# Sixth looked-up table, table splitting shared between ScalarE and VectorE in borrowed gather space, and a last pair handled as two half tiles

A Trainium2 kernel in raw Bass, reviewed for correctness before it was run.

## The reference

~~~python
import numpy as np
import jax
import jax.numpy as jnp
def _softmax(x, axis=-1):
    return jax.nn.softmax(x, axis=axis)
def _gelu(x):
    return jax.nn.gelu(x, approximate=True)
def _silu(x):
    return jax.nn.silu(x)
def _sigmoid(x):
    return jax.nn.sigmoid(x)
def _layernorm(x, axis=-1, eps=1e-05):
    m = jnp.mean(x, axis=axis, keepdims=True)
    v = jnp.var(x, axis=axis, keepdims=True)
    return (x - m) / jnp.sqrt(v + eps)
def _scatter_add(tgt, idx, src, axis=0):
    return tgt.at[idx].add(src)
def _segment_sum(src, seg, n):
    return jax.ops.segment_sum(src, seg, n)
kernel_name = 'mk_dlrm_tower_d1_rec_r8_c88e78'
def setup_inputs(seed: int=0):
    np.random.seed(seed)
    _w = jnp.asarray
    def _rec_inputs():
        import jax
        import jax.numpy as jnp
        _tk = jax.random.key(seed)
        ids = jnp.stack([jax.random.randint(jax.random.fold_in(_tk, 200 + f), (2048,), 0, v, jnp.int32) for f, v in enumerate([1250, 1000, 125000, 1250, 1250, 1250, 12500, 1000, 12500, 12500, 1250, 1000, 12500, 1250, 1250, 1250, 1000, 1250, 1000, 1000, 12500, 1000, 1250, 1000, 1250, 1000])], axis=1)
        tbl_0 = 0.05 * jax.random.normal(jax.random.fold_in(_tk, 500 + 0), (1250, 128), jnp.float32)
        tbl_1 = 0.05 * jax.random.normal(jax.random.fold_in(_tk, 500 + 1), (1000, 128), jnp.float32)
        tbl_2 = 0.05 * jax.random.normal(jax.random.fold_in(_tk, 500 + 2), (125000, 128), jnp.float32)
        tbl_3 = 0.05 * jax.random.normal(jax.random.fold_in(_tk, 500 + 3), (1250, 128), jnp.float32)
        tbl_4 = 0.05 * jax.random.normal(jax.random.fold_in(_tk, 500 + 4), (1250, 128), jnp.float32)
        tbl_5 = 0.05 * jax.random.normal(jax.random.fold_in(_tk, 500 + 5), (1250, 128), jnp.float32)
        tbl_6 = 0.05 * jax.random.normal(jax.random.fold_in(_tk, 500 + 6), (12500, 128), jnp.float32)
        tbl_7 = 0.05 * jax.random.normal(jax.random.fold_in(_tk, 500 + 7), (1000, 128), jnp.float32)
        tbl_8 = 0.05 * jax.random.normal(jax.random.fold_in(_tk, 500 + 8), (12500, 128), jnp.float32)
        tbl_9 = 0.05 * jax.random.normal(jax.random.fold_in(_tk, 500 + 9), (12500, 128), jnp.float32)
        tbl_10 = 0.05 * jax.random.normal(jax.random.fold_in(_tk, 500 + 10), (1250, 128), jnp.float32)
        tbl_11 = 0.05 * jax.random.normal(jax.random.fold_in(_tk, 500 + 11), (1000, 128), jnp.float32)
        tbl_12 = 0.05 * jax.random.normal(jax.random.fold_in(_tk, 500 + 12), (12500, 128), jnp.float32)
        tbl_13 = 0.05 * jax.random.normal(jax.random.fold_in(_tk, 500 + 13), (1250, 128), jnp.float32)
        tbl_14 = 0.05 * jax.random.normal(jax.random.fold_in(_tk, 500 + 14), (1250, 128), jnp.float32)
        tbl_15 = 0.05 * jax.random.normal(jax.random.fold_in(_tk, 500 + 15), (1250, 128), jnp.float32)
        tbl_16 = 0.05 * jax.random.normal(jax.random.fold_in(_tk, 500 + 16), (1000, 128), jnp.float32)
        tbl_17 = 0.05 * jax.random.normal(jax.random.fold_in(_tk, 500 + 17), (1250, 128), jnp.float32)
        tbl_18 = 0.05 * jax.random.normal(jax.random.fold_in(_tk, 500 + 18), (1000, 128), jnp.float32)
        tbl_19 = 0.05 * jax.random.normal(jax.random.fold_in(_tk, 500 + 19), (1000, 128), jnp.float32)
        tbl_20 = 0.05 * jax.random.normal(jax.random.fold_in(_tk, 500 + 20), (12500, 128), jnp.float32)
        tbl_21 = 0.05 * jax.random.normal(jax.random.fold_in(_tk, 500 + 21), (1000, 128), jnp.float32)
        tbl_22 = 0.05 * jax.random.normal(jax.random.fold_in(_tk, 500 + 22), (1250, 128), jnp.float32)
        tbl_23 = 0.05 * jax.random.normal(jax.random.fold_in(_tk, 500 + 23), (1000, 128), jnp.float32)
        tbl_24 = 0.05 * jax.random.normal(jax.random.fold_in(_tk, 500 + 24), (1250, 128), jnp.float32)
        tbl_25 = 0.05 * jax.random.normal(jax.random.fold_in(_tk, 500 + 25), (1000, 128), jnp.float32)
        _rk = jax.random.fold_in(_tk, 7)
        r_bottom_output = -0.000520686 + 1.00062 * jax.random.normal(jax.random.fold_in(_rk, 101), (2048, 128), jnp.float32)
        W_top1 = 0.0456912 * jax.random.normal(jax.random.fold_in(_tk, 801), (479, 512), jnp.float32)
        W_top2 = 0.0441942 * jax.random.normal(jax.random.fold_in(_tk, 802), (512, 256), jnp.float32)
        W_top3 = 0.0625 * jax.random.normal(jax.random.fold_in(_tk, 803), (256, 1), jnp.float32)
        b_top1 = jnp.zeros((512,), jnp.float32)
        b_top2 = jnp.zeros((256,), jnp.float32)
        return (r_bottom_output, ids, tbl_0, tbl_1, tbl_2, tbl_3, tbl_4, tbl_5, tbl_6, tbl_7, tbl_8, tbl_9, tbl_10, tbl_11, tbl_12, tbl_13, tbl_14, tbl_15, tbl_16, tbl_17, tbl_18, tbl_19, tbl_20, tbl_21, tbl_22, tbl_23, tbl_24, tbl_25, W_top1, b_top1, W_top2, b_top2, W_top3)
    r_bottom_output, ids, tbl_0, tbl_1, tbl_2, tbl_3, tbl_4, tbl_5, tbl_6, tbl_7, tbl_8, tbl_9, tbl_10, tbl_11, tbl_12, tbl_13, tbl_14, tbl_15, tbl_16, tbl_17, tbl_18, tbl_19, tbl_20, tbl_21, tbl_22, tbl_23, tbl_24, tbl_25, W_top1, b_top1, W_top2, b_top2, W_top3 = _rec_inputs()
    def _L0_rec_setup():
        import jax, jax.numpy as jnp
        import numpy as np
        NUM_FEATURES = 27
        _TRIU_I, _TRIU_J = np.triu_indices(NUM_FEATURES, k=1)
        key = jax.random.key(seed)
        k1, k2 = jax.random.split(key)
        bottom_output = jax.random.normal(k1, (2048, 128), dtype=jnp.float32)
        embeddings = jax.random.normal(k2, (2048, 26, 128), dtype=jnp.float32)
        return {'bottom_output': bottom_output, 'embeddings': embeddings}
    _L0_rec_all = _L0_rec_setup()
    _L0_rec_in = {k: v for k, v in _L0_rec_all.items() if k in ()}
    del _L0_rec_all
    return {'r_bottom_output': r_bottom_output, 'ids': ids, 'tbl_0': tbl_0, 'tbl_1': tbl_1, 'tbl_2': tbl_2, 'tbl_3': tbl_3, 'tbl_4': tbl_4, 'tbl_5': tbl_5, 'tbl_6': tbl_6, 'tbl_7': tbl_7, 'tbl_8': tbl_8, 'tbl_9': tbl_9, 'tbl_10': tbl_10, 'tbl_11': tbl_11, 'tbl_12': tbl_12, 'tbl_13': tbl_13, 'tbl_14': tbl_14, 'tbl_15': tbl_15, 'tbl_16': tbl_16, 'tbl_17': tbl_17, 'tbl_18': tbl_18, 'tbl_19': tbl_19, 'tbl_20': tbl_20, 'tbl_21': tbl_21, 'tbl_22': tbl_22, 'tbl_23': tbl_23, 'tbl_24': tbl_24, 'tbl_25': tbl_25, 'W_top1': W_top1, 'b_top1': b_top1, 'W_top2': W_top2, 'b_top2': b_top2, 'W_top3': W_top3}
def reference(r_bottom_output, ids, tbl_0, tbl_1, tbl_2, tbl_3, tbl_4, tbl_5, tbl_6, tbl_7, tbl_8, tbl_9, tbl_10, tbl_11, tbl_12, tbl_13, tbl_14, tbl_15, tbl_16, tbl_17, tbl_18, tbl_19, tbl_20, tbl_21, tbl_22, tbl_23, tbl_24, tbl_25, W_top1, b_top1, W_top2, b_top2, W_top3):
    import jax
    import jax.numpy as jnp
    def _L0_rec_ref(bottom_output, embeddings):
        import jax, jax.numpy as jnp
        import numpy as np
        NUM_FEATURES = 27
        _TRIU_I, _TRIU_J = np.triu_indices(NUM_FEATURES, k=1)
        all_emb = jnp.concatenate([bottom_output[:, None, :], embeddings], axis=1)
        gram = jnp.einsum('bfd,bgd->bfg', all_emb, all_emb)
        return gram[:, _TRIU_I, _TRIU_J]
    e = jnp.stack([tbl_0[ids[:, 0]], tbl_1[ids[:, 1]], tbl_2[ids[:, 2]], tbl_3[ids[:, 3]], tbl_4[ids[:, 4]], tbl_5[ids[:, 5]], tbl_6[ids[:, 6]], tbl_7[ids[:, 7]], tbl_8[ids[:, 8]], tbl_9[ids[:, 9]], tbl_10[ids[:, 10]], tbl_11[ids[:, 11]], tbl_12[ids[:, 12]], tbl_13[ids[:, 13]], tbl_14[ids[:, 14]], tbl_15[ids[:, 15]], tbl_16[ids[:, 16]], tbl_17[ids[:, 17]], tbl_18[ids[:, 18]], tbl_19[ids[:, 19]], tbl_20[ids[:, 20]], tbl_21[ids[:, 21]], tbl_22[ids[:, 22]], tbl_23[ids[:, 23]], tbl_24[ids[:, 24]], tbl_25[ids[:, 25]]], axis=1)
    z = _L0_rec_ref(r_bottom_output, e)
    z = z.reshape(z.shape[0], -1)
    h = jnp.concatenate([z, r_bottom_output], axis=1)
    h = jnp.maximum(h @ W_top1 + b_top1, 0.0)
    h = jnp.maximum(h @ W_top2 + b_top2, 0.0)
    y = h @ W_top3
    return y
_drawn_inputs = setup_inputs
def setup_inputs(seed=0):
    import zlib
    import numpy as np
    out = dict(_drawn_inputs(seed))
    spreads = {'b_top1': (0.0, 0.1), 'b_top2': (0.0, 0.1)}
    factors = {}
    for name, (base, spread) in spreads.items():
        noise = np.random.default_rng([zlib.crc32(name.encode()), seed]).standard_normal(out[name].shape)
        drawn = base * np.exp(spread * noise) if base else spread * noise
        out[name] = jnp.asarray(drawn.astype(out[name].dtype))
    for name, factor in factors.items():
        out[name] = (out[name] * factor).astype(out[name].dtype)
    return out
~~~

## The kernel before

This version passed the check below.

~~~python
from contextlib import ExitStack
import numpy as np
import concourse.bass as bass
from concourse import mybir
ACT = mybir.ActivationFunctionType
ALU = mybir.AluOpType
F32 = mybir.dt.float32
BF16 = mybir.dt.bfloat16
I32 = mybir.dt.int32
P = 128
NUM_TABLES = 26
F = NUM_TABLES + 1
LOOKED_UP = (17, 20, 22, 24, 26)
GATHERED = [f for f in range(1, F) if f not in LOOKED_UP]
GROUP = 4
PARTS = 3
def evenly_spaced(features, most):
    runs = []
    for f in features:
        run = runs[-1] if runs else []
        if run and len(run) < most and (len(run) == 1 or f - run[-1] == run[-1] - run[-2]):
            run.append(f)
        else:
            runs.append([f])
    return runs
GROUPS = evenly_spaced(GATHERED, GROUP)
NG = len(GROUPS)
NL = len(LOOKED_UP)
QUAD = 32
NQUAD = P // QUAD
HALVES = 2
PER_QUAD = P // HALVES // NQUAD
PAIR = 2 * P
CHUNKS = 3
TRIPLES = []
ZROWS = 0
for t in range(0, F - 1, CHUNKS):
    TRIPLES.append((t, t + 1, ZROWS, F - 1 - t))
    ZROWS += F - 1 - t
assert ZROWS <= P
def tower(nc, bottomT, ids, ids_rows, tables, W1, b1, W2, b2, W3, out):
    B = bottomT.shape[1]
    TILES = B // P
    NPAIR_TILES = B // PAIR
    H1, H2 = W1.shape[1], W2.shape[1]
    M1, M2 = H1 // P, H2 // P
    chunk_rows = [ZROWS] * CHUNKS + [P]
    NPAIRS = F * (F - 1) // 2
    V = tables[LOOKED_UP[0] - 1].shape[0]
    VCHUNKS = -(-V // P)
    VROWS = V // VCHUNKS
    assert VROWS * VCHUNKS == V and all(tables[f - 1].shape[0] == V for f in LOOKED_UP)
    PACKED = 16 * len(TRIPLES)
    with ExitStack() as ctx:
        def sb(name, shape, dt=F32):
            return ctx.enter_context(nc.sbuf_tensor(name, shape, dt))
        def sem(name):
            return ctx.enter_context(nc.semaphore(name))
        identity = sb("identity", [P, P])
        ids_all = sb("ids_all", [P, TILES + 1, NUM_TABLES], I32)
        ids_now = [sb(f"ids_now{p}", [P, NUM_TABLES], I32) for p in range(2)]
        rows = [sb(f"rows{p}", [P, F, P]) for p in range(2)]
        embT = sb("embT", [P, PAIR, F])
        row_number_i = sb("row_number_i", [P, VCHUNKS], I32)
        row_number = sb("row_number", [P, VCHUNKS])
        ids_wide = sb("ids_wide", [P, NL, B], I32)
        onehot = [sb(f"onehot{b}", [P, VCHUNKS, PAIR], BF16) for b in range(2)]
        small = [sb(f"small{b}", [P, VCHUNKS, P]) for b in range(2)]
        parts = sb("parts", [P, NL, PARTS, VCHUNKS, P], BF16)
        bottom = sb("bottom", [P, B])
        gram = sb("gram", [F, F, PAIR])
        z = sb("z", [P, CHUNKS, PAIR])
        w1 = sb("w1", [P, CHUNKS + 1, H1])
        w2 = sb("w2", [P, M1, H2])
        w3 = sb("w3", [P, M2])
        bias1 = sb("bias1", [P, M1])
        bias2 = sb("bias2", [P, M2])
        h1 = sb("h1", [P, M1, PAIR])
        h2 = sb("h2", [P, M2, PAIR])
        y = sb("y", [1, PAIR])
        turned = [ctx.enter_context(nc.psum_tensor(f"turned{b}", [P, GROUP, P], F32)) for b in range(2)]
        gram_ps = [ctx.enter_context(nc.psum_tensor(f"gram_ps{h}", [P, PER_QUAD, F], F32)) for h in range(HALVES)]
        looked_ps = [ctx.enter_context(nc.psum_tensor(f"looked_ps{b}", [P, 512], F32)) for b in range(2)]
        mlp_ps = [ctx.enter_context(nc.psum_tensor(f"mlp_ps{b}", [P, 512], F32)) for b in range(2)]
        y_ps = mlp_ps[0][0:1, 0:PAIR]
        ids_loaded = sem("ids_loaded")
        bottom_loaded = sem("bottom_loaded")
        weights_loaded = sem("weights_loaded")
        identity_zero = sem("identity_zero")
        identity_ready = sem("identity_ready")
        pad_ready = sem("pad_ready")
        ids_staged = sem("ids_staged")
        tile_begun = sem("tile_begun")
        gathered = [[sem(f"gathered{p}_{g}") for g in range(NG)] for p in range(2)]
        group_turned = sem("group_turned")
        group_placed = sem("group_placed")
        bottom_placed = sem("bottom_placed")
        wide_loaded = sem("wide_loaded")
        numbers_made = sem("numbers_made")
        numbers_ready = sem("numbers_ready")
        small_loaded = [sem(f"small_loaded{b}") for b in range(2)]
        part_done = sem("part_done")
        onehot_built = sem("onehot_built")
        looked_up = sem("looked_up")
        lookup_placed = sem("lookup_placed")
        w1_zero = sem("w1_zero")
        gram_done = sem("gram_done")
        gram_moved = sem("gram_moved")
        z_packed = sem("z_packed")
        h1_done = sem("h1_done")
        h1_ready = sem("h1_ready")
        h2_done = sem("h2_done")
        h2_ready = sem("h2_ready")
        y_done = sem("y_done")
        y_ready = sem("y_ready")
        y_stored = sem("y_stored")
        WEIGHT_LOADS = F - 1 + 1 + 4
        PART_STEPS = 2 * PARTS - 1
        def uses_before(i, n):
            if n >= 2:
                return NL * i + n - 1
            return NL * i - (NL - n) % 2
        block = ctx.enter_context(nc.Block())
        @block.sync
        def _(sp):
            sp.dma_start(ids_all[:, 0:TILES, :], ids.rearrange("(t p) f -> p t f", p=P)).then_inc(ids_loaded, 16)
            sp.dma_start(bottom[:], bottomT).then_inc(bottom_loaded, 16)
            for n, f in enumerate(LOOKED_UP):
                sp.dma_start(ids_wide[:, n, :], ids_rows[n:n + 1, :].to_broadcast([P, B])).then_inc(wide_loaded, 16)
            sp.wait_ge(w1_zero, 1)
            w1_row = 0
            for f in range(F - 1):
                first_f, first_g, row, n = TRIPLES[f // CHUNKS]
                row += f + 1 - first_g
                n = F - 1 - f
                sp.dma_start(w1[row:row + n, f - first_f, :], W1[w1_row:w1_row + n, :]).then_inc(weights_loaded, 16)
                w1_row += n
            sp.dma_start(w1[:, CHUNKS, :], W1[NPAIRS:NPAIRS + P, :]).then_inc(weights_loaded, 16)
            def pack(i, first):
                if not first:
                    sp.wait_ge(h1_done, M1 * i)
                sp.wait_ge(gram_moved, 2 * HALVES * (i + 1))
                for f, g, row, n in TRIPLES:
                    sp.dma_start(z[row:row + n, :, :], gram[g:g + n, f:f + CHUNKS, :]).then_inc(z_packed, 16)
            pack(0, True)
            with sp.Fori(1, NPAIR_TILES) as i:
                pack(i, False)
        @block.gpsimd
        def _(pool):
            pool.memset(identity[:], 0.0).then_inc(identity_zero, 1)
            pool.wait_ge(identity_zero, 1)
            pool.affine_select(out=identity[:], in_=identity[:], compare_op=ALU.not_equal, fill=1.0, base=0,
                               pattern=[[-1, P]], channel_multiplier=1).then_inc(identity_ready, 1)
            pool.iota(row_number_i[:], pattern=[[VROWS, VCHUNKS]], base=0, channel_multiplier=1).then_inc(numbers_made, 1)
            def gather(i, p, first):
                if not first:
                    pool.wait_ge(group_turned, NG * (2 * i + p - 1))
                pool.wait_ge(ids_staged, 2 * i + p + 1)
                pool.sem_inc(tile_begun, 1)
                for g, features in enumerate(GROUPS):
                    for f in features:
                        pool.indirect_dma_start(
                            rows[p][:, f, :], None, tables[f - 1],
                            bass.IndirectOffsetOnAxis(ap=ids_now[p][:, f - 1:f], axis=0),
                        ).then_inc(gathered[p][g], 16)
            for p in range(2):
                gather(0, p, True)
            with pool.Fori(1, NPAIR_TILES) as i:
                for p in range(2):
                    gather(i, p, False)
        @block.tensor
        def _(pe):
            def look_up(i, first):
                for n in range(NL):
                    pe.wait_ge(onehot_built, NL * i + n + 1)
                    if not (first and n < 2):
                        pe.wait_ge(lookup_placed, uses_before(i, n))
                    for c in range(VCHUNKS):
                        for part in range(PARTS):
                            mm = pe.matmul(looked_ps[n % 2][:, 0:PAIR], parts[0:VROWS, n, part, c, :],
                                           onehot[n % 2][0:VROWS, c, :], start=(c == 0 and part == 0),
                                           stop=(c == VCHUNKS - 1 and part == PARTS - 1))
                    mm.then_inc(looked_up, 1)
            def turn(i, p, first):
                for g, features in enumerate(GROUPS):
                    b = (NG * p + g) % 2
                    pe.wait_ge(gathered[p][g], 16 * len(features) * (i + 1))
                    if not (first and NG * p + g < 2):
                        pe.wait_ge(group_placed, NG * (2 * i + p) + g - 1)
                    for k, f in enumerate(features):
                        mm = pe.transpose(turned[b][:, k, :], rows[p][:, f, :], identity[:])
                    mm.then_inc(group_turned, 1)
            def grams(i, p, first):
                pe.wait_ge(group_placed, NG * (2 * i + p + 1))
                pe.wait_ge(bottom_placed, i + 1)
                pe.wait_ge(lookup_placed, NL * (i + 1))
                for h in range(HALVES):
                    if not (first and p == 0):
                        pe.wait_ge(gram_moved, HALVES * (2 * i + p - 1) + h + 1)
                    for q in range(PER_QUAD):
                        for c in range(NQUAD):
                            e = embT[:, P * p + (h * NQUAD + c) * PER_QUAD + q, :]
                            mm = pe.matmul(gram_ps[h][QUAD * c:QUAD * c + F, q, :], e, e, start=True, stop=True)
                    mm.then_inc(gram_done, 1)
            def mlp(j, first):
                pe.wait_ge(z_packed, PACKED * (j + 1))
                for m in range(M1):
                    if m == 0 and not first:
                        pe.wait_ge(y_ready, j)
                    if m >= 2:
                        pe.wait_ge(h1_ready, M1 * j + m - 1)
                    for k, n in enumerate(chunk_rows):
                        x = z[0:n, k, :] if k < CHUNKS else bottom[:, bass.ds(PAIR * j, PAIR)]
                        mm = pe.matmul(mlp_ps[m % 2][:, 0:PAIR], w1[0:n, k, P * m:P * m + P], x,
                                       start=(k == 0), stop=(k == CHUNKS))
                    mm.then_inc(h1_done, 1)
                for m in range(M2):
                    for k in range(M1):
                        if m == 0:
                            pe.wait_ge(h1_ready, M1 * j + max(k + 1, M1 - 1))
                        mm = pe.matmul(mlp_ps[m % 2][:, 0:PAIR], w2[:, k, P * m:P * m + P], h1[:, k, :],
                                       start=(k == 0), stop=(k == M1 - 1))
                    mm.then_inc(h2_done, 1)
                for k in range(M2):
                    pe.wait_ge(h2_ready, M2 * j + k + 1)
                    mm = pe.matmul(y_ps, w3[:, k:k + 1], h2[:, k, :], start=(k == 0), stop=(k == M2 - 1))
                mm.then_inc(y_done, 1)
            pe.wait_ge(identity_ready, 1)
            pe.wait_ge(part_done, PART_STEPS * NL)
            look_up(0, True)
            for p in range(2):
                turn(0, p, True)
                grams(0, p, True)
            pe.wait_ge(weights_loaded, 16 * WEIGHT_LOADS)
            pe.wait_ge(bottom_loaded, 16)
            look_up(1, False)
            turn(1, 0, False)
            grams(1, 0, False)
            mlp(0, True)
            turn(1, 1, False)
            grams(1, 1, False)
            with pe.Fori(2, NPAIR_TILES) as i:
                look_up(i, False)
                turn(i, 0, False)
                grams(i, 0, False)
                mlp(i - 1, False)
                turn(i, 1, False)
                grams(i, 1, False)
            mlp(NPAIR_TILES - 1, False)
        @block.vector
        def _(dve):
            def stage_ids(t, slot):
                dve.tensor_copy(ids_now[slot][:], ids_all[:, bass.ds(t, 1), :].rearrange("p a f -> p (a f)")).then_inc(ids_staged, 1)
            def build_onehots(i, first):
                for n in range(NL):
                    if not (first and n < 2):
                        dve.wait_ge(looked_up, uses_before(i, n))
                    for c in range(VCHUNKS):
                        ins = dve.tensor_scalar(onehot[n % 2][:, c, :], ids_wide[:, n, bass.ds(PAIR * i, PAIR)],
                                                row_number[:, c:c + 1], None, ALU.is_equal)
                    ins.then_inc(onehot_built, 1)
            def place_bottom(i, first):
                if not first:
                    dve.wait_ge(gram_done, 2 * HALVES * i)
                dve.tensor_copy(embT[:, :, 0], bottom[:, bass.ds(PAIR * i, PAIR)]).then_inc(bottom_placed, 1)
            def place(i, p, first):
                if not first:
                    dve.wait_ge(gram_done, HALVES * (2 * i + p - 1))
                for g, features in enumerate(GROUPS):
                    n = len(features)
                    step = features[1] - features[0] if n > 1 else 1
                    dve.wait_ge(group_turned, NG * (2 * i + p) + g + 1)
                    dve.tensor_copy(embT[:, P * p:P * p + P, features[0]:features[-1] + 1:step],
                                    turned[(NG * p + g) % 2][:, 0:n, :].rearrange("p f s -> p s f"),
                                    ).then_inc(group_placed, 1)
            dve.memset(ids_all[:, TILES, :], 0).then_inc(pad_ready, 1)
            dve.wait_ge(ids_loaded, 16)
            stage_ids(0, 0)
            dve.memset(w1[:], 0.0).then_inc(w1_zero, 1)
            dve.wait_ge(pad_ready, 1)
            stage_ids(1, 1)
            dve.wait_ge(numbers_made, 1)
            dve.tensor_copy(row_number[:], row_number_i[:]).then_inc(numbers_ready, 1)
            for n in range(NL):
                x = small[n % 2][0:VROWS]
                dve.wait_ge(small_loaded[n % 2], 16 * (n // 2 + 1))
                for part in range(PARTS):
                    dve.tensor_copy(parts[0:VROWS, n, part], x).then_inc(part_done, 1)
                    if part < PARTS - 1:
                        dve.wait_ge(part_done, PART_STEPS * n + 2 * part + 1)
                        dve.tensor_tensor(x, x, parts[0:VROWS, n, part], ALU.subtract).then_inc(part_done, 1)
                        dve.wait_ge(part_done, PART_STEPS * n + 2 * part + 2)
            dve.wait_ge(numbers_ready, 1)
            dve.wait_ge(wide_loaded, 16 * NL)
            build_onehots(0, True)
            dve.wait_ge(bottom_loaded, 16)
            place_bottom(0, True)
            place(0, 0, True)
            stage_ids(2, 0)
            place(0, 1, True)
            with dve.Fori(1, NPAIR_TILES) as i:
                stage_ids(2 * i + 1, 1)
                build_onehots(i, False)
                place_bottom(i, False)
                place(i, 0, False)
                stage_ids(2 * i + 2, 0)
                place(i, 1, False)
        @block.scalar
        def _(act):
            for n, f in enumerate(LOOKED_UP):
                if n >= 2:
                    act.wait_ge(part_done, PART_STEPS * (n - 1))
                act.dma_start(small[n % 2][0:VROWS], tables[f - 1].rearrange("(c p) d -> p c d", p=VROWS)
                              ).then_inc(small_loaded[n % 2], 16)
            act.dma_start(w2[:], W2.rearrange("(k p) n -> p k n", p=P)).then_inc(weights_loaded, 16)
            for tile, dram in ((w3, W3), (bias1, b1), (bias2, b2)):
                act.dma_start(tile[:], dram).then_inc(weights_loaded, 16)
            def move_gram(i, p, first):
                if p == 0 and not first:
                    act.wait_ge(z_packed, PACKED * i)
                for h in range(HALVES):
                    act.wait_ge(gram_done, HALVES * (2 * i + p) + h + 1)
                    for c in range(NQUAD):
                        s = P * p + (h * NQUAD + c) * PER_QUAD
                        ins = act.copy(gram[:, :, s:s + PER_QUAD],
                                       gram_ps[h][QUAD * c:QUAD * c + F, :, :].rearrange("f s g -> f g s"))
                    ins.then_inc(gram_moved, 1)
            def place_lookups(i, first):
                if not first:
                    act.wait_ge(gram_done, 2 * HALVES * i)
                for n, f in enumerate(LOOKED_UP):
                    act.wait_ge(looked_up, NL * i + n + 1)
                    act.copy(embT[:, :, f], looked_ps[n % 2][:, 0:PAIR]).then_inc(lookup_placed, 1)
            def mlp(j, first):
                for m in range(M1):
                    act.wait_ge(h1_done, M1 * j + m + 1)
                    if m == 0 and not first:
                        act.wait_ge(h2_done, M2 * j)
                    act.activation(h1[:, m, :], mlp_ps[m % 2][:, 0:PAIR], ACT.Relu, bias=bias1[:, m:m + 1]).then_inc(h1_ready, 1)
                for m in range(M2):
                    act.wait_ge(h2_done, M2 * j + m + 1)
                    if m == 0 and not first:
                        act.wait_ge(y_done, j)
                    act.activation(h2[:, m, :], mlp_ps[m % 2][:, 0:PAIR], ACT.Relu, bias=bias2[:, m:m + 1]).then_inc(h2_ready, 1)
                act.wait_ge(y_done, j + 1)
                if not first:
                    act.wait_ge(y_stored, 16 * j)
                act.copy(y[:], y_ps).then_inc(y_ready, 1)
                act.wait_ge(y_ready, j + 1)
                act.dma_start(out[:, bass.ds(PAIR * j, PAIR)], y[:]).then_inc(y_stored, 16)
            place_lookups(0, True)
            for p in range(2):
                move_gram(0, p, True)
            act.wait_ge(weights_loaded, 16 * WEIGHT_LOADS)
            place_lookups(1, False)
            move_gram(1, 0, False)
            mlp(0, True)
            move_gram(1, 1, False)
            with act.Fori(2, NPAIR_TILES) as i:
                place_lookups(i, False)
                move_gram(i, 0, False)
                mlp(i - 1, False)
                move_gram(i, 1, False)
            mlp(NPAIR_TILES - 1, False)
            act.wait_ge(y_stored, 16 * NPAIR_TILES)
def kernel(**inputs):
    import concourse.bacc as bacc
    from concourse.bass_utils import run_bass_kernel_spmd
    nc = bacc.Bacc("TRN2", target_bir_lowering=False, num_devices=1)
    arrays = {}
    def dram(name, a):
        arrays[name] = np.ascontiguousarray(a)
        return nc.dram_tensor(name, arrays[name].shape, mybir.dt.from_np(arrays[name].dtype), kind="ExternalInput").ap()
    bottomT = dram("bottomT", np.asarray(inputs["r_bottom_output"]).T)
    ids = dram("ids", inputs["ids"])
    ids_rows = dram("ids_rows", np.asarray(inputs["ids"]).T[[f - 1 for f in LOOKED_UP]])
    tables = [dram(f"tbl_{n}", inputs[f"tbl_{n}"]) for n in range(NUM_TABLES)]
    W1 = dram("W1", inputs["W_top1"])
    b1 = dram("b1", np.asarray(inputs["b_top1"]).reshape(-1, P).T)
    W2 = dram("W2", inputs["W_top2"])
    b2 = dram("b2", np.asarray(inputs["b_top2"]).reshape(-1, P).T)
    W3 = dram("W3", np.asarray(inputs["W_top3"]).reshape(-1, P).T)
    B = arrays["ids"].shape[0]
    out = nc.dram_tensor("out", (1, B), F32, kind="ExternalOutput").ap()
    tower(nc, bottomT, ids, ids_rows, tables, W1, b1, W2, b2, W3, out)
    r = run_bass_kernel_spmd(nc, [arrays], core_ids=[0])
    return np.asarray(r.results[0]["out"]).reshape(B, 1)
~~~

## The change

The change moves feature 12 from the gathers to the one-hot lookup, making six looked-up tables. To fit in SBUF and start sooner, it stages the small tables in `rows[1]`. ScalarE makes the bf16 casts, VectorE makes the residuals and interleaves the first one-hots, and TensorE starts each lookup once that table's parts exist. The id broadcast is split so the first pair's ids arrive early. The last pair goes through packing and the MLP as two 128-column halves, which shortens the tail.

~~~diff
--- before.py
+++ after.py
@@ -9,9 +9,9 @@
 I32 = mybir.dt.int32
 P = 128
 NUM_TABLES = 26
 F = NUM_TABLES + 1
-LOOKED_UP = (17, 20, 22, 24, 26)
+LOOKED_UP = (12, 17, 20, 22, 24, 26)
 GATHERED = [f for f in range(1, F) if f not in LOOKED_UP]
 GROUP = 4
 PARTS = 3
 def evenly_spaced(features, most):
@@ -64,9 +64,10 @@
         row_number_i = sb("row_number_i", [P, VCHUNKS], I32)
         row_number = sb("row_number", [P, VCHUNKS])
         ids_wide = sb("ids_wide", [P, NL, B], I32)
         onehot = [sb(f"onehot{b}", [P, VCHUNKS, PAIR], BF16) for b in range(2)]
-        small = [sb(f"small{b}", [P, VCHUNKS, P]) for b in range(2)]
+        SLOTS = F // VCHUNKS
+        small = [rows[1][0:VROWS, VCHUNKS * b:VCHUNKS * (b + 1), :] for b in range(SLOTS)]
         parts = sb("parts", [P, NL, PARTS, VCHUNKS, P], BF16)
         bottom = sb("bottom", [P, B])
         gram = sb("gram", [F, F, PAIR])
         z = sb("z", [P, CHUNKS, PAIR])
@@ -95,12 +96,14 @@
         group_turned = sem("group_turned")
         group_placed = sem("group_placed")
         bottom_placed = sem("bottom_placed")
         wide_loaded = sem("wide_loaded")
+        rest_loaded = sem("rest_loaded")
         numbers_made = sem("numbers_made")
         numbers_ready = sem("numbers_ready")
-        small_loaded = [sem(f"small_loaded{b}") for b in range(2)]
-        part_done = sem("part_done")
+        small_loaded = [sem(f"small_loaded{b}") for b in range(SLOTS)]
+        part_cast = sem("part_cast")
+        rest_left = sem("rest_left")
         onehot_built = sem("onehot_built")
         looked_up = sem("looked_up")
         lookup_placed = sem("lookup_placed")
         w1_zero = sem("w1_zero")
@@ -114,9 +117,9 @@
         y_done = sem("y_done")
         y_ready = sem("y_ready")
         y_stored = sem("y_stored")
         WEIGHT_LOADS = F - 1 + 1 + 4
-        PART_STEPS = 2 * PARTS - 1
+        LAST = NPAIR_TILES - 1
         def uses_before(i, n):
             if n >= 2:
                 return NL * i + n - 1
             return NL * i - (NL - n) % 2
@@ -125,9 +128,11 @@
         def _(sp):
             sp.dma_start(ids_all[:, 0:TILES, :], ids.rearrange("(t p) f -> p t f", p=P)).then_inc(ids_loaded, 16)
             sp.dma_start(bottom[:], bottomT).then_inc(bottom_loaded, 16)
             for n, f in enumerate(LOOKED_UP):
-                sp.dma_start(ids_wide[:, n, :], ids_rows[n:n + 1, :].to_broadcast([P, B])).then_inc(wide_loaded, 16)
+                sp.dma_start(ids_wide[:, n, 0:PAIR], ids_rows[n:n + 1, 0:PAIR].to_broadcast([P, PAIR])).then_inc(wide_loaded, 16)
+            for n in range(NL):
+                sp.dma_start(ids_wide[:, n, PAIR:B], ids_rows[n:n + 1, PAIR:B].to_broadcast([P, B - PAIR])).then_inc(rest_loaded, 16)
             sp.wait_ge(w1_zero, 1)
             w1_row = 0
             for f in range(F - 1):
                 first_f, first_g, row, n = TRIPLES[f // CHUNKS]
@@ -135,25 +140,30 @@
                 n = F - 1 - f
                 sp.dma_start(w1[row:row + n, f - first_f, :], W1[w1_row:w1_row + n, :]).then_inc(weights_loaded, 16)
                 w1_row += n
             sp.dma_start(w1[:, CHUNKS, :], W1[NPAIRS:NPAIRS + P, :]).then_inc(weights_loaded, 16)
-            def pack(i, first):
-                if not first:
-                    sp.wait_ge(h1_done, M1 * i)
-                sp.wait_ge(gram_moved, 2 * HALVES * (i + 1))
+            def pack(b, moved, at=0, width=PAIR, first=False):
+                if not first:
+                    sp.wait_ge(h1_done, M1 * b)
+                sp.wait_ge(gram_moved, HALVES * moved)
                 for f, g, row, n in TRIPLES:
-                    sp.dma_start(z[row:row + n, :, :], gram[g:g + n, f:f + CHUNKS, :]).then_inc(z_packed, 16)
-            pack(0, True)
-            with sp.Fori(1, NPAIR_TILES) as i:
-                pack(i, False)
+                    sp.dma_start(z[row:row + n, :, at:at + width],
+                                 gram[g:g + n, f:f + CHUNKS, at:at + width]).then_inc(z_packed, 16)
+            pack(0, 2, first=True)
+            with sp.Fori(1, LAST) as i:
+                pack(i, 2 * i + 2)
+            pack(LAST, TILES - 1, 0, P)
+            pack(LAST + 1, TILES, P, P)
         @block.gpsimd
         def _(pool):
             pool.memset(identity[:], 0.0).then_inc(identity_zero, 1)
             pool.wait_ge(identity_zero, 1)
             pool.affine_select(out=identity[:], in_=identity[:], compare_op=ALU.not_equal, fill=1.0, base=0,
                                pattern=[[-1, P]], channel_multiplier=1).then_inc(identity_ready, 1)
             pool.iota(row_number_i[:], pattern=[[VROWS, VCHUNKS]], base=0, channel_multiplier=1).then_inc(numbers_made, 1)
             def gather(i, p, first):
+                if first and p == 1:
+                    pool.wait_ge(part_cast, PARTS * NL)
                 if not first:
                     pool.wait_ge(group_turned, NG * (2 * i + p - 1))
                 pool.wait_ge(ids_staged, 2 * i + p + 1)
                 pool.sem_inc(tile_begun, 1)
@@ -171,8 +181,10 @@
         @block.tensor
         def _(pe):
             def look_up(i, first):
                 for n in range(NL):
+                    if first:
+                        pe.wait_ge(part_cast, PARTS * (n + 1))
                     pe.wait_ge(onehot_built, NL * i + n + 1)
                     if not (first and n < 2):
                         pe.wait_ge(lookup_placed, uses_before(i, n))
                     for c in range(VCHUNKS):
@@ -201,33 +213,32 @@
                         for c in range(NQUAD):
                             e = embT[:, P * p + (h * NQUAD + c) * PER_QUAD + q, :]
                             mm = pe.matmul(gram_ps[h][QUAD * c:QUAD * c + F, q, :], e, e, start=True, stop=True)
                     mm.then_inc(gram_done, 1)
-            def mlp(j, first):
+            def mlp(j, column, width=PAIR, at=0, first=False):
                 pe.wait_ge(z_packed, PACKED * (j + 1))
                 for m in range(M1):
                     if m == 0 and not first:
                         pe.wait_ge(y_ready, j)
                     if m >= 2:
                         pe.wait_ge(h1_ready, M1 * j + m - 1)
                     for k, n in enumerate(chunk_rows):
-                        x = z[0:n, k, :] if k < CHUNKS else bottom[:, bass.ds(PAIR * j, PAIR)]
-                        mm = pe.matmul(mlp_ps[m % 2][:, 0:PAIR], w1[0:n, k, P * m:P * m + P], x,
+                        x = z[0:n, k, at:at + width] if k < CHUNKS else bottom[:, bass.ds(column, width)]
+                        mm = pe.matmul(mlp_ps[m % 2][:, 0:width], w1[0:n, k, P * m:P * m + P], x,
                                        start=(k == 0), stop=(k == CHUNKS))
                     mm.then_inc(h1_done, 1)
                 for m in range(M2):
                     for k in range(M1):
                         if m == 0:
                             pe.wait_ge(h1_ready, M1 * j + max(k + 1, M1 - 1))
-                        mm = pe.matmul(mlp_ps[m % 2][:, 0:PAIR], w2[:, k, P * m:P * m + P], h1[:, k, :],
+                        mm = pe.matmul(mlp_ps[m % 2][:, 0:width], w2[:, k, P * m:P * m + P], h1[:, k, 0:width],
                                        start=(k == 0), stop=(k == M1 - 1))
                     mm.then_inc(h2_done, 1)
                 for k in range(M2):
                     pe.wait_ge(h2_ready, M2 * j + k + 1)
-                    mm = pe.matmul(y_ps, w3[:, k:k + 1], h2[:, k, :], start=(k == 0), stop=(k == M2 - 1))
+                    mm = pe.matmul(y_ps[:, 0:width], w3[:, k:k + 1], h2[:, k, 0:width], start=(k == 0), stop=(k == M2 - 1))
                 mm.then_inc(y_done, 1)
             pe.wait_ge(identity_ready, 1)
-            pe.wait_ge(part_done, PART_STEPS * NL)
             look_up(0, True)
             for p in range(2):
                 turn(0, p, True)
                 grams(0, p, True)
@@ -235,31 +246,37 @@
             pe.wait_ge(bottom_loaded, 16)
             look_up(1, False)
             turn(1, 0, False)
             grams(1, 0, False)
-            mlp(0, True)
+            mlp(0, 0, first=True)
             turn(1, 1, False)
             grams(1, 1, False)
-            with pe.Fori(2, NPAIR_TILES) as i:
+            with pe.Fori(2, LAST) as i:
                 look_up(i, False)
                 turn(i, 0, False)
                 grams(i, 0, False)
-                mlp(i - 1, False)
+                mlp(i - 1, PAIR * (i - 1))
                 turn(i, 1, False)
                 grams(i, 1, False)
-            mlp(NPAIR_TILES - 1, False)
+            look_up(LAST, False)
+            turn(LAST, 0, False)
+            grams(LAST, 0, False)
+            mlp(LAST - 1, PAIR * (LAST - 1))
+            mlp(LAST, B - PAIR, P, 0)
+            turn(LAST, 1, False)
+            grams(LAST, 1, False)
+            mlp(LAST + 1, B - P, P, P)
         @block.vector
         def _(dve):
             def stage_ids(t, slot):
                 dve.tensor_copy(ids_now[slot][:], ids_all[:, bass.ds(t, 1), :].rearrange("p a f -> p (a f)")).then_inc(ids_staged, 1)
-            def build_onehots(i, first):
-                for n in range(NL):
-                    if not (first and n < 2):
-                        dve.wait_ge(looked_up, uses_before(i, n))
-                    for c in range(VCHUNKS):
-                        ins = dve.tensor_scalar(onehot[n % 2][:, c, :], ids_wide[:, n, bass.ds(PAIR * i, PAIR)],
-                                                row_number[:, c:c + 1], None, ALU.is_equal)
-                    ins.then_inc(onehot_built, 1)
+            def build_onehot(i, n, first):
+                if not (first and n < 2):
+                    dve.wait_ge(looked_up, uses_before(i, n))
+                for c in range(VCHUNKS):
+                    ins = dve.tensor_scalar(onehot[n % 2][:, c, :], ids_wide[:, n, bass.ds(PAIR * i, PAIR)],
+                                            row_number[:, c:c + 1], None, ALU.is_equal)
+                ins.then_inc(onehot_built, 1)
             def place_bottom(i, first):
                 if not first:
                     dve.wait_ge(gram_done, 2 * HALVES * i)
                 dve.tensor_copy(embT[:, :, 0], bottom[:, bass.ds(PAIR * i, PAIR)]).then_inc(bottom_placed, 1)
@@ -275,44 +292,52 @@
                                     ).then_inc(group_placed, 1)
             dve.memset(ids_all[:, TILES, :], 0).then_inc(pad_ready, 1)
             dve.wait_ge(ids_loaded, 16)
             stage_ids(0, 0)
-            dve.memset(w1[:], 0.0).then_inc(w1_zero, 1)
             dve.wait_ge(pad_ready, 1)
             stage_ids(1, 1)
             dve.wait_ge(numbers_made, 1)
             dve.tensor_copy(row_number[:], row_number_i[:]).then_inc(numbers_ready, 1)
             for n in range(NL):
-                x = small[n % 2][0:VROWS]
-                dve.wait_ge(small_loaded[n % 2], 16 * (n // 2 + 1))
-                for part in range(PARTS):
-                    dve.tensor_copy(parts[0:VROWS, n, part], x).then_inc(part_done, 1)
-                    if part < PARTS - 1:
-                        dve.wait_ge(part_done, PART_STEPS * n + 2 * part + 1)
-                        dve.tensor_tensor(x, x, parts[0:VROWS, n, part], ALU.subtract).then_inc(part_done, 1)
-                        dve.wait_ge(part_done, PART_STEPS * n + 2 * part + 2)
-            dve.wait_ge(numbers_ready, 1)
-            dve.wait_ge(wide_loaded, 16 * NL)
-            build_onehots(0, True)
+                for part in range(PARTS - 1):
+                    dve.wait_ge(part_cast, PARTS * n + part + 1)
+                    x = small[n % SLOTS]
+                    dve.tensor_tensor(x, x, parts[0:VROWS, n, part], ALU.subtract).then_inc(rest_left, 1)
+                    if part == 0:
+                        dve.wait_ge(numbers_ready, 1)
+                        dve.wait_ge(wide_loaded, 16 * NL)
+                        build_onehot(0, n, True)
+            dve.memset(w1[:], 0.0).then_inc(w1_zero, 1)
             dve.wait_ge(bottom_loaded, 16)
             place_bottom(0, True)
             place(0, 0, True)
             stage_ids(2, 0)
             place(0, 1, True)
+            dve.wait_ge(rest_loaded, 16 * NL)
             with dve.Fori(1, NPAIR_TILES) as i:
                 stage_ids(2 * i + 1, 1)
-                build_onehots(i, False)
+                for n in range(NL):
+                    build_onehot(i, n, False)
                 place_bottom(i, False)
                 place(i, 0, False)
                 stage_ids(2 * i + 2, 0)
                 place(i, 1, False)
         @block.scalar
         def _(act):
-            for n, f in enumerate(LOOKED_UP):
-                if n >= 2:
-                    act.wait_ge(part_done, PART_STEPS * (n - 1))
-                act.dma_start(small[n % 2][0:VROWS], tables[f - 1].rearrange("(c p) d -> p c d", p=VROWS)
-                              ).then_inc(small_loaded[n % 2], 16)
+            def load_small(n):
+                act.dma_start(small[n % SLOTS], tables[LOOKED_UP[n] - 1].rearrange("(c p) d -> p c d", p=VROWS)
+                              ).then_inc(small_loaded[n % SLOTS], 16)
+            for n in range(SLOTS):
+                load_small(n)
+            for n in range(NL):
+                act.wait_ge(small_loaded[n % SLOTS], 16 * (n // SLOTS + 1))
+                for part in range(PARTS):
+                    if part > 0:
+                        act.wait_ge(rest_left, (PARTS - 1) * n + part)
+                    act.copy(parts[0:VROWS, n, part], small[n % SLOTS]).then_inc(part_cast, 1)
+                if n + SLOTS < NL:
+                    act.wait_ge(part_cast, PARTS * (n + 1))
+                    load_small(n + SLOTS)
             act.dma_start(w2[:], W2.rearrange("(k p) n -> p k n", p=P)).then_inc(weights_loaded, 16)
             for tile, dram in ((w3, W3), (bias1, b1), (bias2, b2)):
                 act.dma_start(tile[:], dram).then_inc(weights_loaded, 16)
             def move_gram(i, p, first):
@@ -330,40 +355,47 @@
                     act.wait_ge(gram_done, 2 * HALVES * i)
                 for n, f in enumerate(LOOKED_UP):
                     act.wait_ge(looked_up, NL * i + n + 1)
                     act.copy(embT[:, :, f], looked_ps[n % 2][:, 0:PAIR]).then_inc(lookup_placed, 1)
-            def mlp(j, first):
+            def mlp(j, column, width=PAIR, first=False):
                 for m in range(M1):
                     act.wait_ge(h1_done, M1 * j + m + 1)
                     if m == 0 and not first:
                         act.wait_ge(h2_done, M2 * j)
-                    act.activation(h1[:, m, :], mlp_ps[m % 2][:, 0:PAIR], ACT.Relu, bias=bias1[:, m:m + 1]).then_inc(h1_ready, 1)
+                    act.activation(h1[:, m, 0:width], mlp_ps[m % 2][:, 0:width], ACT.Relu,
+                                   bias=bias1[:, m:m + 1]).then_inc(h1_ready, 1)
                 for m in range(M2):
                     act.wait_ge(h2_done, M2 * j + m + 1)
                     if m == 0 and not first:
                         act.wait_ge(y_done, j)
-                    act.activation(h2[:, m, :], mlp_ps[m % 2][:, 0:PAIR], ACT.Relu, bias=bias2[:, m:m + 1]).then_inc(h2_ready, 1)
+                    act.activation(h2[:, m, 0:width], mlp_ps[m % 2][:, 0:width], ACT.Relu,
+                                   bias=bias2[:, m:m + 1]).then_inc(h2_ready, 1)
                 act.wait_ge(y_done, j + 1)
                 if not first:
                     act.wait_ge(y_stored, 16 * j)
-                act.copy(y[:], y_ps).then_inc(y_ready, 1)
+                act.copy(y[:, 0:width], y_ps[:, 0:width]).then_inc(y_ready, 1)
                 act.wait_ge(y_ready, j + 1)
-                act.dma_start(out[:, bass.ds(PAIR * j, PAIR)], y[:]).then_inc(y_stored, 16)
+                act.dma_start(out[:, bass.ds(column, width)], y[:, 0:width]).then_inc(y_stored, 16)
             place_lookups(0, True)
             for p in range(2):
                 move_gram(0, p, True)
             act.wait_ge(weights_loaded, 16 * WEIGHT_LOADS)
             place_lookups(1, False)
             move_gram(1, 0, False)
-            mlp(0, True)
+            mlp(0, 0, first=True)
             move_gram(1, 1, False)
-            with act.Fori(2, NPAIR_TILES) as i:
+            with act.Fori(2, LAST) as i:
                 place_lookups(i, False)
                 move_gram(i, 0, False)
-                mlp(i - 1, False)
+                mlp(i - 1, PAIR * (i - 1))
                 move_gram(i, 1, False)
-            mlp(NPAIR_TILES - 1, False)
-            act.wait_ge(y_stored, 16 * NPAIR_TILES)
+            place_lookups(LAST, False)
+            move_gram(LAST, 0, False)
+            mlp(LAST - 1, PAIR * (LAST - 1))
+            mlp(LAST, B - PAIR, P)
+            move_gram(LAST, 1, False)
+            mlp(LAST + 1, B - P, P)
+            act.wait_ge(y_stored, 16 * (LAST + 2))
 def kernel(**inputs):
     import concourse.bacc as bacc
     from concourse.bass_utils import run_bass_kernel_spmd
     nc = bacc.Bacc("TRN2", target_bir_lowering=False, num_devices=1)
~~~

## The check

The check is the build for the chip, then a run in the instruction-level simulator with its race detector on. The run must end, and the outputs must be finite and agree with the reference within bounds. The ways it can end:

A. it passes
B. a data race: two accesses to the same memory (SBUF, PSUM or DRAM) that nothing orders, a PSUM bank conflict among them
C. a semaphore race: a wait that different increments can meet, or an increment or clear that is not ordered with a wait and can change what the wait sees
D. deadlock or hang: instructions wait on each other for ever, whether the build finds the cycle, the simulator stops, or the run times out
E. NaN or inf turns up in an output or on the way
F. wrong values: finite, but they differ from the reference by more than the check allows
G. a read of memory that was never written or still holds another tile's data, or an access out of bounds
H. the build refuses the kernel: no space, an operand or instruction that the hardware rules do not allow, or a check of the builder such as low-precision accumulation
I. the chip stops the program with an error

## The review, before the run

**Constants.** `LOOKED_UP` has NL = 6. Its tables 11, 16, 19, 21, 23 and 25 all have 1000 rows, so VCHUNKS = 8, VROWS = 125 and SLOTS = 27 // 8 = 3. GROUPS becomes 1–4, 5–8, 9–11, 13–16, 18–19 and 21/23/25, so NG stays 6.

**Least trusted: the prologue, where ScalarE, VectorE and TensorE now depend on one another per table.**

- ScalarE runs the whole cast loop over n = 0..5 before it reaches `place_lookups(0, True)`, the first place that increments `lookup_placed`. For each n its third cast waits on `act.wait_ge(rest_left, (PARTS - 1) * n + part)`, which is 2n + 2.
- VectorE supplies that count with its second subtract for n. That subtract comes after `build_onehot(0, n, True)`, which for n ≥ 2 waits on `looked_up >= uses_before(0, n)` = n − 1.
- TensorE raises `looked_up` to n + 1 after lookup n. For n ≥ 2 it first waits on `lookup_placed >= n - 1`, because `looked_ps` has only two buffers.

Trace:

- Tables 0 and 1 need no earlier lookup. TensorE finishes them and `looked_up` = 2.
- At n = 2 TensorE waits for `lookup_placed >= 1`. ScalarE is still casting, so the count is 0.
- VectorE at n = 2 and n = 3 needs `looked_up` of 1 and 2, and passes. `onehot_built` reaches 4 and `rest_left` reaches 8.
- At n = 4 VectorE makes the first subtract (`rest_left` = 9), then waits in `build_onehot` for `looked_up >= 3`.
- ScalarE at n = 4 makes two casts (`part_cast` = 14), then waits for `rest_left >= 10`.

This is a closed cycle. ScalarE waits for VectorE's second subtract, VectorE waits for TensorE's third lookup, and TensorE waits for ScalarE's first placement. No other code increments `lookup_placed`, `looked_up` or `rest_left`. SP is stuck behind `w1_zero`, now after this loop, and GpSimd's second gather is stuck on `part_cast >= 18`. The earlier version had no such cycle because VectorE made all parts alone before any one-hot.

**Could anything fail earlier?**

- SBUF: the tensors come to about 210,450 bytes per partition. The Trainium skill's SBUF page gives about 208 KiB usable (212,992), so they fit, narrowly.
- Staging slots: a reload into `small[n % SLOTS]` follows the third cast's completion, which itself follows both subtracts. The RAW and WAR pairs between ScalarE and VectorE are ordered by `part_cast` and `rest_left`.
- `rows[1]` alias: `pool.wait_ge(part_cast, PARTS * NL)` protects the first gather into it.
- `ids_wide`: the two column ranges are disjoint, and each is waited on at the full count, 96.
- Numerics: three bf16 parts with fp32 residuals keep the earlier scheme; only the casting engine changes.
- `row_number` is ordered by `numbers_ready`. Both VectorE SBUF operands start at partition 0.

**Steady state, if it were reached.** `uses_before` for n < 2 has inverted parity: n = 1 asks for 6i − 1 where 6i is needed. Other waits cover it. `grams` has already waited for all NL × i placements, and `place` has waited for transposes that follow the lookups in TensorE order.

**Tail.** `pack(LAST, TILES - 1, 0, P)` waits for `gram_moved` 30 and `h1_done` 28. The last pack waits for 32 and 32. `z_packed` ends at 144 × 9, matching `mlp(LAST + 1)`. `move_gram(LAST, 1)` writes the other column half from the one `pack(LAST)` reads. The final `y_stored` wait, 16 × 9, matches nine stores. These are safe.

Chances: A 3%, B 2%, C 1%, D 91%, E 0.5%, F 0.5%, G 0.5%, H 1%, I 0.5%.

Forecast: D.

## The result

The version deadlocked.

~~~text
DeadlockException: Deadlock detected!
simulate(): machine quiescent with 54 timeline(s) still parked — deadlock:
  core 0 I-224: parked on SemWait { wait: SyncWait { sync_type: semaphore, id: 130, ant_name: Some("part_cast"), wait_mode: sem_ge_imm, wait_value: Some(18), wait_reg: None }, receive_overhead_ns: 8 }
  core 0 I-2735: parked on SemWait { wait: SyncWait { sync_type: semaphore, id: 133, ant_name: Some("looked_up"), wait_mode: sem_ge_imm, wait_value: Some(3), wait_reg: None }, receive_overhead_ns: 7 }
  core 0 I-2736: parked on DeviceAcquire { device: Engine { engine: DVE, component: WAIT_STAGE }, role: OTHER, parts: DeviceParts { mask: 65535, mode: 0 } }
  core 0 I-2737: parked on DeviceAcquire { device: Engine { engine: DVE, component: WAIT_STAGE }, role: OTHER, parts: DeviceParts { mask: 65535, mode: 0 } }
  core 0 I-2738: parked on DeviceAcquire { device: Engine { engine: DVE, component: WAIT_STAGE }, role: OTHER, parts: DeviceParts { mask: 65535, mode: 0 } }
  core 0 I-2739: parked on DeviceAcquire { device: Engine { engine: DVE, component: WAIT_STAGE }, role: OTHER, parts: DeviceParts { mask: 65535, mode: 0 } }
  core 0 I-2740: parked on DeviceAcquire { device: Engine { engine: DVE, component: WAIT_STAGE }, role: OTHER, parts: DeviceParts { mask: 65535, mode: 0 } }
  core 0 I-2741: parked on DeviceAcquire { device: Engine { engine: DVE, component: WAIT_STAGE }, role: OTHER, parts: DeviceParts { mask: 65535, mode: 0 } }
  core 0 I-2742: parked on DeviceAcquire { device: Engine { engine: DVE, component: WAIT_STAGE }, role: OTHER, parts: DeviceParts { mask: 65535, mode: 0 } }
  core 0 I-2744: parked on DeviceAcquire { device: Engine { engine: DVE, component: WAIT_STAGE }, role: OTHER, parts: DeviceParts { mask: 65535, mode: 0 } }
  core 0 I-3024: parked on SemWait { wait: SyncWait { sync_type: semaphore, id: 131, ant_name: Some("rest_left"), wait_mode: sem_ge_imm, wait_value: Some(10), wait_reg: None }, receive_overhead_ns: 8 }
  core 0 I-3026: parked on DeviceAcquire { device: Engine { engine: Activation, component: WAIT_STAGE }, role: OTHER, parts: DeviceParts { mask: 65535, mode: 0 } }
  core 0 I-3028: parked on DeviceAcquire { device: Engine { engine: Activation, component: WAIT_STAGE }, role: OTHER, parts: DeviceParts { mask: 65535, mode: 0 } }
  core 0 I-3030: parked on DeviceAcquire { device: Engine { engine: Activation, component: WAIT_STAGE }, role: OTHER, parts: DeviceParts { mask: 65535, mode: 0 } }
[cut]
~~~

## The repair

A later version passed the same check. Against the failing version:

~~~diff
--- before.py
+++ after.py
@@ -323,11 +323,21 @@
                 place(i, 1, False)
         @block.scalar
         def _(act):
+            def place_lookup(i, n):
+                act.wait_ge(looked_up, NL * i + n + 1)
+                act.copy(embT[:, :, LOOKED_UP[n]], looked_ps[n % 2][:, 0:PAIR]).then_inc(lookup_placed, 1)
+            def place_lookups(i):
+                act.wait_ge(gram_done, 2 * HALVES * i)
+                for n in range(NL):
+                    place_lookup(i, n)
             def load_small(n):
                 act.dma_start(small[n % SLOTS], tables[LOOKED_UP[n] - 1].rearrange("(c p) d -> p c d", p=VROWS)
                               ).then_inc(small_loaded[n % SLOTS], 16)
             for n in range(SLOTS):
                 load_small(n)
+            act.dma_start(w2[:], W2.rearrange("(k p) n -> p k n", p=P)).then_inc(weights_loaded, 16)
+            for tile, dram in ((w3, W3), (bias1, b1), (bias2, b2)):
+                act.dma_start(tile[:], dram).then_inc(weights_loaded, 16)
             for n in range(NL):
                 act.wait_ge(small_loaded[n % SLOTS], 16 * (n // SLOTS + 1))
                 for part in range(PARTS):
@@ -337,9 +347,9 @@
                 if n + SLOTS < NL:
                     act.wait_ge(part_cast, PARTS * (n + 1))
                     load_small(n + SLOTS)
-            act.dma_start(w2[:], W2.rearrange("(k p) n -> p k n", p=P)).then_inc(weights_loaded, 16)
-            for tile, dram in ((w3, W3), (bias1, b1), (bias2, b2)):
-                act.dma_start(tile[:], dram).then_inc(weights_loaded, 16)
+                if n > 0:
+                    place_lookup(0, n - 1)
+            place_lookup(0, NL - 1)
             def move_gram(i, p, first):
                 if p == 0 and not first:
                     act.wait_ge(z_packed, PACKED * i)
@@ -350,12 +360,6 @@
                         ins = act.copy(gram[:, :, s:s + PER_QUAD],
                                        gram_ps[h][QUAD * c:QUAD * c + F, :, :].rearrange("f s g -> f g s"))
                     ins.then_inc(gram_moved, 1)
-            def place_lookups(i, first):
-                if not first:
-                    act.wait_ge(gram_done, 2 * HALVES * i)
-                for n, f in enumerate(LOOKED_UP):
-                    act.wait_ge(looked_up, NL * i + n + 1)
-                    act.copy(embT[:, :, f], looked_ps[n % 2][:, 0:PAIR]).then_inc(lookup_placed, 1)
             def mlp(j, column, width=PAIR, first=False):
                 for m in range(M1):
                     act.wait_ge(h1_done, M1 * j + m + 1)
@@ -375,20 +379,19 @@
                 act.copy(y[:, 0:width], y_ps[:, 0:width]).then_inc(y_ready, 1)
                 act.wait_ge(y_ready, j + 1)
                 act.dma_start(out[:, bass.ds(column, width)], y[:, 0:width]).then_inc(y_stored, 16)
-            place_lookups(0, True)
             for p in range(2):
                 move_gram(0, p, True)
             act.wait_ge(weights_loaded, 16 * WEIGHT_LOADS)
-            place_lookups(1, False)
+            place_lookups(1)
             move_gram(1, 0, False)
             mlp(0, 0, first=True)
             move_gram(1, 1, False)
             with act.Fori(2, LAST) as i:
-                place_lookups(i, False)
+                place_lookups(i)
                 move_gram(i, 0, False)
                 mlp(i - 1, PAIR * (i - 1))
                 move_gram(i, 1, False)
-            place_lookups(LAST, False)
+            place_lookups(LAST)
             move_gram(LAST, 0, False)
             mlp(LAST - 1, PAIR * (LAST - 1))
             mlp(LAST, B - PAIR, P)
~~~

## Which parts matter

Each of these was run through the same check:

- only the part of the repair at lines 326 to 326 (from `def load_small(n):`) of the failing version: deadlocked, as before
- only the part of the repair at lines 331 to 331 (from `for n in range(NL):`) of the failing version: deadlocked, as before
- only the part of the repair at lines 378 to 378 (from `place_lookups(0, True)`) of the failing version: deadlocked, as before
- the repair without its part at lines 331 to 331 (from `for n in range(NL):`) of the failing version: deadlocked, as before

## Why

The fault is a three-engine cycle in the prologue. It comes from three placements in program order.

- **ScalarE.** The whole cast loop `for n in range(NL):` stands before `place_lookups(0, True)`, the first code that increments `lookup_placed`. Inside the loop the third cast of table n waits at `act.wait_ge(rest_left, (PARTS - 1) * n + part)` for 2n + 2.
- **VectorE.** For each n the first subtract comes first, then `build_onehot(0, n, True)`, then the second subtract. For n ≥ 2 the one-hot waits on `looked_up >= uses_before(0, n)`, which is n − 1.
- **TensorE.** In `look_up(0, True)`, lookup n ≥ 2 waits on `lookup_placed >= n - 1` before the matmul that increments `looked_up`, because `looked_ps` has two buffers.

With NL = 6 the order of events is as follows. Lookups 0 and 1 finish, so `looked_up` is 2. Lookup 2 needs `lookup_placed >= 1`, but the count is 0, since ScalarE has not left the cast loop.

VectorE passes its waits for 1 and 2 at n = 2 and n = 3, and `rest_left` reaches 8. At n = 4 its first subtract makes it 9, and then the one-hot waits for 3. ScalarE makes two casts of table 4 and waits for 2 × 4 + 2 = 10.

The message shows two of the three parties: `looked_up` with `wait_value: Some(3)` among the DVE entries, and `rest_left` with `wait_value: Some(10)` among the Activation entries. The wait for `part_cast` 18 is a bystander. It matches `pool.wait_ge(part_cast, PARTS * NL)`; the other site asking for 18 is TensorE at n = 5, which the trace does not reach. TensorE's own entry is not in the printed part of the message.

The cure is the pair of lines `place_lookup(0, n - 1)` inside the cast loop, under `if n > 0:`, and `place_lookup(0, NL - 1)` after it. Placement 0 now follows the casts of table 1, so lookup 2 can run and raise `looked_up` to 3 before VectorE asks for it at n = 4. For n ≥ 4 the one-hot of table n needs lookup n − 2, which needs placement n − 4. ScalarE issued that placement at step n − 3. Every wait keeps its value, so this removes the cycle and does not merely quiet the check.

The definitions at line 326 and the removal of `place_lookups(0, True)` at line 378 are companions of that cure. Each alone still deadlocked. The removal alone takes away the only early placements.

Issuing the weight loads ahead of the loop does not break the cycle: that part alone, which leaves the old loads in place too, still deadlocked. The run of the repair without line 331 does not show that the early position matters. That variant still deletes the loads from their old place, so `w2`, `w3` and both biases are never loaded. `weights_loaded` could then reach only 27 × 16 = 432 of the 496 that `WEIGHT_LOADS` = 31 demands. That reading comes from the code; its message is not printed. Leaving the loads in their old place beside the interleaved placements was not run.

The sixth table did not create the cycle. By the same counts a list of five also reaches n = 4 (not run). The half-tile tail, the split id broadcast and the borrowed `rows[1]` space have no part in it, and the repair leaves them alone.

## On a chip

It would hang on a chip too: by the code, three in-order engine streams wait on semaphore counts that only the others' later instructions supply. The Trainium skill's page on debugging hangs lists an unsatisfiable set of semaphore waits as a cause of a kernel hang; no chip run is shown.

## The review in hindsight

The forecast was right, and the review named the cycle and the printed stuck counts exactly. The deciding step was placing the first supplier of `lookup_placed` in code order: "ScalarE runs the whole cast loop over n = 0..5 before it reaches `place_lookups(0, True)`".

It then traced trip by trip with real values until n = 4. There it found "waits in `build_onehot` for `looked_up >= 3`" and "waits for `rest_left >= 10`", two of the values the tool printed. It did not stop at n = 2, where TensorE is already blocked while the other two engines still run on.

Its attribution of the stuck GpSimd gather to `part_cast >= 18` also agrees with the message. Its later notes on the tail and on `uses_before` were not tested by this run, which stopped in the prologue; the version that passed keeps that code. No real flaw shows.

## What to carry to other kernels

When work moves to another engine, list what that engine did later in its stream and ask which other engines need it before the new work can finish. Here the casts were put ahead of the placements that freed a two-deep PSUM buffer, and the cycle closed only at the fifth table. So trace a prologue past the depth of its buffers, not just its first trips. When half of a moved block is taken away in a test of parts, check whether the remaining half still does the work before concluding that its position matters.
